# A change to a kernel

A Trainium2 kernel in raw Bass. Each change is traced through the code before it is run; then its result is given, and at the end why.

## The inputs

The reference program's inputs, by name, type and shape:

~~~text
x: float32 [2, 512, 128]
cond_1024: float32 [2, 128]
mask_BxSxSx11_ik0: int32 [2, 512, 512, 11]
L0_cond_W_self: float32 [128, 256]
L0_cond_b_self: float32 [128]
L0_cond_w_bias: float32 [11]
L0_cond_b_bias: float32 []
L0_cond_Wq: float32 [2, 128, 128]
L0_cond_bq: float32 [2, 128]
L0_cond_Wk: float32 [2, 128, 128]
L0_cond_bk: float32 [2, 128]
L0_cond_Wout: float32 [2, 16, 8, 128]
L0_cond_bout: float32 [2, 128]
L1_cond_W_ada: float32 [128, 768]
L1_cond_b_ada: float32 [768]
L1_cond_scale1: float32 [128]
L1_cond_W_qkv: float32 [128, 384]
L1_cond_b_qkv: float32 [384]
L1_cond_W_out: float32 [128, 128]
L1_cond_b_out: float32 [128]
L1_cond_scale2: float32 [128]
L1_cond_W_ff1: float32 [128, 512]
L1_cond_b_ff1: float32 [512]
L1_cond_W_ff2: float32 [512, 128]
L1_cond_b_ff2: float32 [128]
L2_cond_Wm: float32 [128, 768]
L2_cond_bm: float32 [768]
L2_cond_Lam_re: float32 [32]
L2_cond_Lam_im: float32 [32]
L2_cond_B_re: float32 [32, 128]
L2_cond_B_im: float32 [32, 128]
L2_cond_C_re: float32 [128, 32]
L2_cond_C_im: float32 [128, 32]
L2_cond_D_diag: float32 [128]
L2_cond_log_step: float32 [32]
L2_cond_Wc: float32 [128, 256]
L2_cond_bc: float32 [256]
L2_cond_W1: float32 [128, 512]
L2_cond_b1: float32 [512]
L2_cond_W2: float32 [512, 128]
L2_cond_b2: float32 [128]
L3_cond_g1: float32 [128]
L3_cond_g2: float32 [128]
L3_cond_w_qkv: float32 [128, 384]
L3_cond_b_qkv: float32 [384]
L3_cond_w_ao: float32 [128, 128]
L3_cond_b_ao: float32 [128]
L3_cond_w_fc: float32 [128, 1024]
L3_cond_b_fc: float32 [1024]
L3_cond_w_fo: float32 [512, 128]
L3_cond_b_fo: float32 [128]
L3_cond_w_t1: float32 [128, 256]
L3_cond_b_t1: float32 [256]
L3_cond_w_t2: float32 [128, 512]
L3_cond_b_t2: float32 [512]
~~~

## The kernel

This version passes the check below. Parts that the changes do not touch are left out, as marked.

~~~python
from contextlib import ExitStack
import concourse.bass as bass
from concourse import mybir
F32 = mybir.dt.float32
BF16 = mybir.dt.bfloat16
I32 = mybir.dt.int32
ALU = mybir.AluOpType
ACT = mybir.ActivationFunctionType
X_AXIS = mybir.AxisListType.X
P = 128
B, T, D = 2, 512, 128
NB = T // P
# ... lines 13 to 17 left out
RC = HC * M0
RLAST = H0 * M0 - 2 * RC
D1 = D // H1
D3 = D // H3
PAD = 32
# ... lines 23 to 28 stand in the diff
ROUND12 = 1.5 * 2.0 ** 11
TWO_PI = 6.283185307179586
TURN = (6.28125, 0.0019350051879882812, 3.0199159819e-07)
W0 = dict(ident=P, ones=P, wsv=P, wsq=P, wq=2 * P, wk=2 * P, wo=2 * P, kmask0=H0 * M0, vmask0=NC0 * P,
          bself=1, bq0=2, bk0=2, bout0=2, cond=2)
# ... lines 34 to 40 left out
def build_program(nc, w0, w1, w2, w3, rows, xt_in, adj_in, out, q_scr, k_scr):
    with ExitStack() as ctx:
        sems = {}
        def sem(name):
            if name not in sems:
                sems[name] = ctx.enter_context(nc.semaphore(name))
            return sems[name]
        def sb(name, shape, dt=F32):
            return ctx.enter_context(nc.sbuf_tensor(name, shape, dt))
        def arena(name, words):
            return [sb(name, [P, words]), 0]
        def carve(a, shape, dt=F32):
            n = 1
            for k in shape[1:]:
                n *= k
            words = n if dt in (F32, I32) else n // 2
            v = a[0][0:shape[0], a[1]:a[1] + words]
            a[1] += words
            if dt is not F32:
                v = v.bitcast(dt)
            names = "abcd"[:len(shape) - 1]
            if len(names) > 1:
                v = v.rearrange(f"p ({' '.join(names)}) -> p {' '.join(names)}",
                                **{c: k for c, k in zip(names, shape[1:])})
            return v
        packed = {}
        tiles = {}
        for tag, spec in (("w0", W0), ("w1", W1), ("w2", W2), ("w3", W3), ("rw", ROWS)):
            n = sum(spec.values())
# ... lines 70 to 76 left out
        ident, ones = W("ident"), W("ones")
        attn = arena("attn", 23 * 1024)
        early = arena("early", 4 * 1024)
        mlp = arena("mlp", 4 * B * T)
        gT = carve(mlp, [P, 4, B * T])
# ... lines 82 to 121 left out
        X = sb("X", [P, NT, P])
# ... lines 123 to 134 left out
        attn[1] = 0
        v1 = carve(attn, [P, NT, H1, PAD])
# ... lines 137 to 143 left out
        rc1 = sb("rc1", [P, 2, H1])
        attn[1] = 0
        v3 = carve(attn, [P, NIT, NB, G3, PAD])
        qa = [carve(attn, [P, G3, T], BF16) for j in range(2)]
        ka = [carve(attn, [P, G3, T], BF16) for j in range(2)]
# ... lines 149 to 165 stand in the diff
        er = carve(attn, [P, T])
        ei = carve(attn, [P, T])
        tA = carve(attn, [P, T])
        tB = carve(attn, [P, T])
        uw = carve(attn, [P, T])
# ... lines 171 to 177 left out
        attn[1] = tail
        sg3 = carve(attn, [P, 2, T])
        PP = [ctx.enter_context(nc.psum_tensor(f"pp{j}", [P, 2, 512], F32)) for j in range(4)]
        def bank(k):
            return PP[k // 2][:, k % 2, :]
        block = ctx.enter_context(nc.Block())
        pe, dve, act, pool = nc.tensor, nc.vector, nc.scalar, nc.gpsimd
        def tile_cols(i):
            return slice(i * P, (i + 1) * P)
        def half(b):
            return slice(b * T, (b + 1) * T)
        def btiles(b):
            return slice(b * NB, (b + 1) * NB)
        @block.sync
        def _(sp):
            sp.dma_start(tiles["w0"][:, :], w0).then_inc(sem("ld_w0"), 16)
# ... lines 194 to 237 stand in the diff
                  .then_inc(sem("st_out"), 16)
            sp.wait_ge(sem("st_out"), 32)
        freed = {}
        def claim(eng, k, name, value):
# ... lines 242 to 245 left out
        def _(eng):
            def mm(o, l, r, start=True, stop=True):
                return pe.matmul(o, l, r, start=start, stop=stop)
            eng.wait_ge(sem("ld_w0"), 16)
            eng.wait_ge(sem("ld_xT"), 16)
            for b in range(B):
                claim(eng, 6 + b, "keep", b + 1)
                mm(bank(6 + b)[0:1, :], ones[:, 0:1], xT[:, half(b)]).then_inc(sem("rowsum"), 1)
            claim(eng, 5, "qrow", 1)
            for b in range(B):
                last = mm(bank(5)[0:1, b * P:(b + 1) * P], W("cond")[:, b:b + 1], W("wsq"))
            last.then_inc(sem("qrow_mm"), 1)
            for b in range(B):
                claim(eng, b, "sfT", b + 1)
                mm(bank(b), W("wsv"), xT[:, half(b)], True, False)
                eng.wait_ge(sem("keep"), b + 1)
                eng.wait_ge(sem("qrow"), 1)
                mm(bank(b), qrow[:, b * P:(b + 1) * P], keep[:, half(b)], False, True).then_inc(sem("sf_mm"), 1)
            for b in range(B):
                eng.wait_ge(sem("sfT"), b + 1)
                for d in range(2):
                    n = 2 * b + d
                    claim(eng, 2 + n, "qhT", n + 1)
                    mm(bank(2 + n), W("wq")[:, tile_cols(d)], sfT[:, half(b)]).then_inc(sem("qh_mm"), 1)
            claim(eng, 6, "kblk", 4)
            for b in range(B):
                for d in range(2):
                    n = 2 * b + d
                    mm(bank(6)[:, 32 * n:32 * n + M0], W("wk")[:, tile_cols(d)], sfT[:, b * T:b * T + M0])\
                        .then_inc(sem("kh_mm"), 1)
            for b in range(B):
                eng.wait_ge(sem("kvrep"), b + 1)
                for d in range(2):
                    n = 2 * b + d
                    claim(eng, 4 + n, "vblk", n + 1)
                    for c in range(NC0):
                        last = mm(bank(4 + n)[0:RC, c * P:(c + 1) * P],
                                  kvrep[b][:, HC * c:HC * c + HC, :].rearrange("p h m -> p (h m)"),
                                  W("wo")[:, tile_cols(d)])
                    last.then_inc(sem("vf_mm"), 1)
            def l0_scores(g):
                b, d, h = g // 4, (g // 2) % 2, g % 2
                pr = PP[g % 2]
# ... lines 289 to 292 left out
                for t in range(2):
                    i = b * NB + 2 * h + t
                    last = mm(pr[:, t, 0:H0 * M0], qhT[d][:, tile_cols(i)],
                              kblk[2 * b + d][:, :, :].rearrange("p h m -> p (h m)"))
                last.then_inc(sem("s0_mm"), 1)
            def l0_turn(g):
                pr = PP[2 + g % 2]
# ... lines 300 to 302 left out
                for t in range(2):
                    for c in range(NC0):
                        n = RC if c < 2 else RLAST
                        last = pe.transpose(pr[0:n, t, c * P:(c + 1) * P],
                                            w0p[:, g % 4, t, c * RC:c * RC + n], ident)
                last.then_inc(sem("w0_tr"), 1)
            def l0_out(b):
# ... lines 310 to 312 left out
                for d in range(2):
                    eng.wait_ge(sem("vblk"), 2 * b + d + 1)
                    for c in range(NC0):
                        n = RC if c < 2 else RLAST
                        last = mm(bank(k), vblk[2 * b + d][0:n, c, :], w0T[2 * b + d][0:n, c, :],
                                  d == 0 and c == 0, d == 1 and c == NC0 - 1)
                last.then_inc(sem("o0_mm"), 1)
            def l0_back(b):
# ... lines 321 to 323 left out
                for w in range(NB):
                    last = pe.transpose(bank(k)[:, tile_cols(w)], xoT[:, tile_cols(b * NB + w)], ident)
# ... lines 326 to 341 left out
            for b in range(B):
                claim(eng, 5 + b, "gate", b + 1)
                mm(bank(5 + b)[:, 0:2 * P], bc_silu[:, b, :], W("wgate1"))
                mm(bank(5 + b)[:, 2 * P:4 * P], bc_cond[:, b, :], W("wgate2")).then_inc(sem("gate_mm"), 1)
# ... lines 346 to 359 left out
            def norm_turn(n):
                for b in range(B):
                    claim(eng, 4 + b, "hT", 2 * n + b + 1)
                    eng.wait_ge(sem("xn"), NT * n + NB * (b + 1))
                    for w in range(NB):
                        last = pe.transpose(bank(4 + b)[:, tile_cols(w)], xn[:, b * NB + w, :], ident)
                    last.then_inc(sem("norm_tr"), 1)
            def mlp_up(n, w):
                for b in range(B):
                    eng.wait_ge(sem("hT"), 2 * (3 if n else 1) + b + 1)
                    for c in range(4):
                        k = 4 * b + c
                        claim(eng, k % 4, "gT", 8 * n + k + 1)
                        mm(bank(k % 4), w[:, tile_cols(c)], hT[:, half(b)]).then_inc(sem("up_mm"), 1)
            def mlp_down(n, w):
                for b in range(B):
                    claim(eng, 6 + b, "xr", 2 * {0: 1, 1: 3, 2: 5}[n] + b + 1)
                    eng.wait_ge(sem("gT"), 8 * n + 4 * b + 4)
                    for wt in range(NB):
                        for c in range(4):
                            last = mm(bank(6 + b)[:, tile_cols(wt)], gT[:, c, tile_cols(b * NB + wt)], w(b, c),
                                      c == 0, c == 3)
                    last.then_inc(sem("down_mm"), 1)
            def qkv(n, w):
                for i in range(NT):
# ... lines 385 to 387 left out
                    mm(bank(6 + i % 2)[:, 0:3 * P], hT[:, tile_cols(i)], w).then_inc(sem("qkv_mm"), 1)
            norm_turn(0)
            qkv(0, W("wqkv1"))
            def l1_qkT(w):
                claim(eng, 6, "qkT1", w + 1)
                eng.wait_ge(sem("rope"), w // NB + 1)
                for j in range(2):
                    last = pe.transpose(bank(6)[:, tile_cols(j)], qk[:, w, j * P:(j + 1) * P], ident)
                last.then_inc(sem("qkT_mm"), 1)
            def l1_scores(w):
# ... lines 398 to 400 left out
                for j in range(2):
                    last = mm(PP[w % 2][:, j, :], qkT1[:, w % 2, 0:P],
                              kb1[:, w % 2, 4 * j:4 * j + 4, :].rearrange("p h k -> p (h k)"))
                last.then_inc(sem("s1_mm"), 1)
            def l1_turn(w):
# ... lines 406 to 408 left out
                for h in range(H1):
                    last = pe.transpose(PP[2][:, h // 4, tile_cols(h % 4)], p1[:, w % 2, h, :], ident)
                last.then_inc(sem("p1_tr"), 1)
            def l1_values(w):
# ... lines 413 to 416 left out
                for h in range(H1):
                    g = h % 4
                    last = mm(bank(6)[PAD * g:PAD * g + PAD, tile_cols(h // 4)], v1[:, w, h, :], pT1[:, w % 2, h, :])
                last.then_inc(sem("pv1_mm"), 1)
            def l1_tokens(w):
                claim(eng, 7, "otok1", w + 1)
                eng.wait_ge(sem("os1"), w + 1)
                for j in range(2):
                    last = pe.transpose(bank(7)[:, tile_cols(j)], os1[:, w % 2, j, :], ident)
# ... lines 426 to 433 left out
                if 0 <= k - 3 < NT:
                    l1_values(k - 3)
                if 0 <= k - 4 < NT:
                    l1_tokens(k - 4)
# ... lines 438 to 444 stand in the diff
                for b in range(B):
                    claim(eng, 2 + b, "xr", 2 * (4 if n else 0) + b + 1)
                    eng.wait_ge(sem("oT"), 2 * n + b + 1)
                    for wt in range(NB):
                        last = mm(bank(2 + b)[:, tile_cols(wt)], oT[:, tile_cols(b * NB + wt)], w(b))
# ... lines 450 to 458 left out
            pe.transpose(bank(0)[:, 0:P], bbar[:, :], ident).then_inc(sem("bbar_tr"), 1)
# ... lines 460 to 463 left out
            for b in range(B):
                eng.wait_ge(sem("hT"), 2 * 2 + b + 1)
                for j in range(2):
                    last = mm(bank(2 + j)[64 * b:64 * b + 64, :], bbT[:, 64 * j:64 * j + 64], hT[:, half(b)])
# ... lines 468 to 470 left out
            for b in range(B):
                claim(eng, 6 + b, "xr", 2 * 2 + b + 1)
                for wt in range(NB):
                    o = bank(6 + b)[:, tile_cols(wt)]
                    mm(o, uw[:, tile_cols(wt)], cga[:, b, :], True, False)
                    mm(o, uw2[:, tile_cols(wt)], cgb[:, b, :], False, False)
                    last = mm(o, hT[:, tile_cols(b * NB + wt)], dg[:, b, :], False, True)
# ... lines 478 to 484 left out
            for b in range(B):
                for j in range(2):
                    n = 2 * b + j
                    claim(eng, n, "res3", n + 1)
                    eng.wait_ge(sem("rope3"), b + 1)
                    for wt in range(NB):
                        last = pe.transpose(bank(n)[:, tile_cols(wt)], qk[:, b * NB + wt, j * P:(j + 1) * P], ident)
                    last.then_inc(sem("qkT3_mm"), 1)
# ... lines 493 to 568 stand in the diff
            for b in range(B):
                eng.wait_ge(sem("hT"), 2 * 5 + b + 1)
                for c in range(4):
                    k = 4 * b + c
                    claim(eng, 2 * (k % 2), "gT", 16 + k + 1)
                    claim(eng, 2 * (k % 2) + 1, "sg3", k + 1)
                    mm(bank(2 * (k % 2) + 1), W("wfc")[:, tile_cols(4 + c)], hT[:, half(b)]).then_inc(sem("fc_mm"), 1)
                    mm(bank(2 * (k % 2)), W("wfc")[:, tile_cols(c)], hT[:, half(b)]).then_inc(sem("fc_mm"), 1)
            mlp_down(2, lambda b, c: W("wfo")[:, tile_cols(c)])
        @block.scalar
        def _(eng):
            eng.dma_start(xT[:, :], xt_in).then_inc(sem("ld_xT"), 16)
            eng.dma_start(adj[0][:, :], adj_in[0]).then_inc(sem("ld_adj0"), 16)
            eng.dma_start(tiles["rw"][:, :], rows.to_broadcast([P, sum(ROWS.values())])).then_inc(sem("ld_rows"), 16)
            eng.dma_start(tiles["w1"][:, :], w1).then_inc(sem("ld_w1"), 16)
            def ident_act(o, i, bias=None, scale=None):
# ... lines 585 to 587 left out
                if scale is not None:
                    kw["scale"] = scale
# ... lines 590 to 593 left out
            act.copy(qrow[:, :], bank(5)[0:1, 0:2 * P]).then_inc(sem("qrow"), 1)
# ... lines 595 to 604 left out
            def l0_exp(g):
                eng.wait_ge(sem("sub0"), g + 1)
                act.activation(w0p[:, g % 4, :, :], w0p[:, g % 4, :, :], ACT.Exp).then_inc(sem("exp0"), 1)
            def l0_evac(g):
                b, d, h = g // 4, (g // 2) % 2, g % 2
                dst = w0T[2 * b + d]
                cols = slice(2 * h * P, 2 * h * P + 2 * P)
                pr = PP[2 + g % 2]
                eng.wait_ge(sem("w0_tr"), g + 1)
                act.copy(dst[:, 0:2, cols].rearrange("r c (t q) -> r t c q", t=2),
                         pr[0:RC, :, 0:2 * P].rearrange("r t (c q) -> r t c q", c=2)).then_inc(sem("w0T"), 1)
                act.copy(dst[0:RLAST, 2, cols].rearrange("r (t q) -> r t q", t=2),
                         pr[0:RLAST, :, 2 * P:3 * P]).then_inc(sem("w0T"), 1)
            def x0_evac(b):
                eng.wait_ge(sem("l0_back"), b + 1)
                act.copy(X[:, btiles(b), :].rearrange("p w f -> p (w f)"), bank(5 + 2 * b)).then_inc(sem("x0"), 1)
# ... lines 621 to 640 left out
            def oT_evac(n):
                for b in range(B):
                    eng.wait_ge(sem("oT_mm"), 2 * n + b + 1)
                    act.copy(oT[:, half(b)], bank(b)).then_inc(sem("oT"), 1)
            norm_evac(0)
            for k in range(NT + 3):
                w = k
                if w < NT:
# ... lines 649 to 652 left out
                    act.copy(qkT1[:, w % 2, :], bank(6)[:, 0:2 * P]).then_inc(sem("qkT1"), 1)
                w = k - 2
                if 0 <= w < NT:
# ... lines 656 to 658 left out
                    act.copy(pT1[:, w % 2, :, :].rearrange("p h q -> p (h q)"),
                             PP[2][:, :, :].rearrange("p a q -> p (a q)")).then_inc(sem("pT1"), 1)
                w = k - 3
                if 0 <= w < NT:
# ... lines 663 to 665 left out
                    act.copy(os1[:, w % 2, :, :].rearrange("p a q -> p (a q)"), bank(6)[:, 0:2 * P])\
                       .then_inc(sem("os1"), 1)
                w = k - 1
                if 0 <= w < NT:
                    eng.wait_ge(sem("sub1"), w + 1)
                    act.activation(p1[:, w % 2, :, :], p1[:, w % 2, :, :], ACT.Exp, scale=float(D1) ** -0.5)\
# ... lines 672 to 675 left out
            act.activation(col[:, 0:1], W("log_step"), ACT.Exp).then_inc(sem("dt"), 1)
            eng.wait_ge(sem("rho_in"), 1)
            act.activation(col[:, 2:3], col[:, 1:2], ACT.Exp).then_inc(sem("rho"), 1)
            eng.wait_ge(sem("turns"), 1)
            act.activation(ei[:, :], tA[:, :], ACT.Sin, scale=TWO_PI).then_inc(sem("rot"), 1)
            eng.wait_ge(sem("turns"), 2)
            act.activation(er[:, :], tB[:, :], ACT.Sin, scale=-TWO_PI, bias=W("halfpi")).then_inc(sem("rot"), 1)
            eng.wait_ge(sem("bbar_tr"), 1)
            act.copy(bbT[:, :], bank(0)[:, 0:P]).then_inc(sem("bbT"), 1)
            norm_evac(2)
            norm_evac(3)
            mlp_act(1, W("bff1_2"))
            norm_evac(4)
            for n in range(2 * B):
                eng.wait_ge(sem("qkT3_mm"), n + 1)
# ... lines 691 to 717 stand in the diff
                c = k % 4
                eng.wait_ge(sem("fc_mm"), 2 * k + 1)
                if k >= 2:
                    eng.wait_ge(sem("gT"), 16 + k - 1)
                act.activation(sg3[:, k % 2, :], bank(2 * (k % 2) + 1), ACT.Silu, bias=W("bfc")[:, 4 + c:5 + c])\
                   .then_inc(sem("sg3"), 1)
        @block.gpsimd
        def _(eng):
            def tt(o, a, b, op):
                return pool.tensor_tensor(o, a, b, op)
            pool.memset(ms3[:, 3:, :], 0.0).then_inc(sem("ms3_pad"), 1)
            pool.memset(mhalf[:, :], -0.5).then_inc(sem("mhalf"), 1)
            eng.wait_ge(sem("ld_w0"), 16)
            pool.tensor_copy(bc_cond[:, :, :], W("cond").unsqueeze(2).to_broadcast([P, B, P])).then_inc(sem("bcast"), 1)
            eng.wait_ge(sem("silu_c"), 1)
            pool.tensor_copy(bc_silu[:, :, :], silu_c[:, :].unsqueeze(2).to_broadcast([P, B, P])).then_inc(sem("bcast"), 1)
            for b in range(B):
                eng.wait_ge(sem("sfT"), b + 1)
                pool.tensor_copy(kvrep[b][:, :, :],
                                 sfT[:, b * T:b * T + M0].unsqueeze(1).to_broadcast([P, NC0 * HC, M0]))\
                    .then_inc(sem("kvrep"), 1)
            def l0_tiles(src, g):
                b, d, h = g // 4, (g // 2) % 2, g % 2
                i = b * NB + 2 * h
                return src[:, d, i * M0:(i + 2) * M0].rearrange("p (t m) -> p t m", t=2).unsqueeze(2)\
                    .to_broadcast([P, 2, H0, M0])
# ... lines 744 to 749 left out
            def l0_norm(g):
                eng.wait_ge(sem("rs0"), g + 1)
                v = w0p[:, g % 4, :, :].rearrange("p t (h m) -> p (t h) m", m=M0)
                tt(v, v, rs0[:, g % 4, :].unsqueeze(2).to_broadcast([P, 2 * H0, M0]), ALU.mult)\
# ... lines 754 to 759 left out
            pool.memset(v1[:, :, :, D1:PAD], 0.0).then_inc(sem("ones_v"), 1)
# ... lines 761 to 766 left out
            def gcols(b, j, n=None):
                g = gate[:, b, j * P:(j + 1) * P]
                return g if n is None else g.unsqueeze(1).to_broadcast([P, n, P])
# ... lines 770 to 773 left out
            def residual(n, bias):
                use = {0: 0, 1: 1, 2: 3, 3: 4, 4: 5}[n]
                for b in range(B):
# ... lines 777 to 780 left out
                    tt(Xb[:, btiles(b), :], X[:, btiles(b), :], bias(b).unsqueeze(1).to_broadcast([P, NB, P]), ALU.add)\
# ... lines 782 to 791 left out
            for w in range(NT):
# ... lines 793 to 795 left out
                tt(kb1[:, w % 2, :, :], qkT1[:, w % 2, P:2 * P].unsqueeze(1).to_broadcast([P, H1, P]),
                   W("kmask1").unsqueeze(2).to_broadcast([P, H1, P]), ALU.mult).then_inc(sem("kb1"), 1)
# ... lines 798 to 810 left out
            pool.memset(v3[:, :, :, :, D3:PAD], 0.0).then_inc(sem("ones_v"), 1)
            eng.wait_ge(sem("ones_v"), 3)
            pool.memset(v3[:, :, :, :, D3:D3 + 1], 1.0).then_inc(sem("ones_v"), 1)
            eng.wait_ge(sem("ones_v"), 4)
            for j in range(2):
                pool.memset(qa[j][64:P, :, :], 0.0).then_inc(sem("zero3"), 1)
                pool.memset(ka[j][64:P, :, :], 0.0).then_inc(sem("zero3a"), 1)
            eng.wait_ge(sem("zero3a"), 2)
            for j in range(2):
                pool.memset(ka[j][AUG:AUG + 3, :, :], 1.0).then_inc(sem("zero3"), 1)
            eng.wait_ge(sem("zero3"), 4)
            pool.tensor_copy(identb[:, :], ident).then_inc(sem("identb"), 1)
# ... lines 823 to 828 left out
            for n in range(2 * B):
                eng.wait_ge(sem("split2"), n + 1)
                tt(split[:, n, 2, :], res3[:, n, :], split[:, n, 1, :], ALU.subtract).then_inc(sem("split3"), 1)
            def values(it, par):
                if not (isinstance(it, int) and it < 2):
                    eng.wait_ge(sem("pv3_mm"), it * 2 - 2)
                pool.tensor_copy(vg[par][:, :, :, :].rearrange("p w h c -> p (w h c)"),
                                 v3[:, :, :, :, :].rearrange("p i w h c -> p (i w h c)")[:, bass.ds(it * 512, 512)])\
                    .then_inc(sem("vg"), 1)
# ... lines 838 to 847 left out
        def _(eng):
            def tt(o, a, b, op):
                return dve.tensor_tensor(o, a, b, op)
# ... lines 851 to 855 left out
            for d in range(2):
                a = adj[d][:, :].rearrange("p (n l) -> p n l", l=L)
                eng.wait_ge(sem(f"ld_adj{d}"), 16)
                dve.tensor_reduce(msum[:, d, :], a, X_AXIS, ALU.add).then_inc(sem("msum"), 1)
# ... lines 860 to 866 left out
                dve.tensor_reduce(mbias[:, d, :], adj_w[:, :, :], X_AXIS, ALU.add).then_inc(sem("mbias"), 1)
# ... lines 868 to 899 left out
            def l0_max(g):
                eng.wait_ge(sem("add0"), g + 1)
                dve.tensor_reduce(mx0[:, g % 4, :], flat(g), X_AXIS, ALU.max).then_inc(sem("mx0"), 1)
# ... lines 903 to 905 left out
            def l0_sum(g):
                eng.wait_ge(sem("exp0"), g + 1)
                dve.tensor_reduce(sm0[:, g % 4, :], flat(g), X_AXIS, ALU.add).then_inc(sem("sm0"), 1)
# ... lines 909 to 919 left out
            def modulation():
# ... lines 921 to 926 left out
                tt(modc[:, :, :], bank(4)[:, 0:24].rearrange("p (j b) -> p j b", b=B),
                   W("bmod").unsqueeze(2).to_broadcast([P, 12, B]), ALU.add).then_inc(sem("modc"), 1)
# ... lines 929 to 935 left out
                tt(modd[:, :, :], bank(7)[:, 0:8].rearrange("p (j b) -> p j b", b=B),
                   W("bmodd").unsqueeze(2).to_broadcast([P, 4, B]), ALU.add).then_inc(sem("modd"), 1)
# ... lines 938 to 965 left out
            def ssm_tables():
# ... lines 967 to 1017 left out
                for b in range(B):
# ... lines 1019 to 1021 left out
                    stt(dg[:, b, :], ident, W("dcol"), g, ALU.mult, ALU.mult).then_inc(sem("cg"), 1)
# ... lines 1023 to 1073 left out
            for b in range(B):
# ... lines 1075 to 1079 left out
                tt(r1, v, W("cos1").unsqueeze(1).to_broadcast([P, n, D1]), ALU.mult).then_inc(sem("rope_t"), 1)
                tt(r2[:, :, 0:hd], v[:, :, hd:D1], W("sin1")[:, 0:hd].unsqueeze(1).to_broadcast([P, n, hd]), ALU.mult)\
                    .then_inc(sem("rope_t"), 1)
                tt(r2[:, :, hd:D1], v[:, :, 0:hd], W("sin1")[:, hd:D1].unsqueeze(1).to_broadcast([P, n, hd]), ALU.mult)\
# ... lines 1084 to 1086 left out
            for k in range(NT + 3):
                w = k
                if w < NT:
                    eng.wait_ge(sem("s1_mm"), w + 1)
                    s = PP[w % 2][:, :, :].rearrange("p a (h k) -> p (a h) k", k=P)
                    dve.tensor_reduce(mx1[:, w % 2, :], s, X_AXIS, ALU.max).then_inc(sem("mx1"), 1)
# ... lines 1093 to 1095 left out
                    tt(p1[:, w % 2, :, :], s, mx1[:, w % 2, :].unsqueeze(2).to_broadcast([P, H1, P]), ALU.subtract)\
                        .then_inc(sem("sub1"), 1)
                w = k - 3
                if 0 <= w < NT:
                    eng.wait_ge(sem("ot1_mm"), w + 1)
                    o = bank(7)[:, 0:2 * P].rearrange("p (h c) -> p h c", c=PAD)
                    dve.reciprocal(rc1[:, w % 2, :], o[:, :, D1]).then_inc(sem("rc1"), 1)
                    eng.wait_ge(sem("rc1"), w + 1)
                    tt(otok[:, w, :].rearrange("p (h c) -> p h c", c=D1), o[:, :, 0:D1],
                       rc1[:, w % 2, :].unsqueeze(2).to_broadcast([P, H1, D1]), ALU.mult).then_inc(sem("otok1"), 1)
# ... lines 1106 to 1118 left out
            dve.tensor_tensor_scan(xs[:, :], col[:, 2:3].to_broadcast([P, T]), uw[:, :], 0.0, ALU.mult, ALU.add)\
# ... lines 1120 to 1127 left out
            for i in range(NT):
# ... lines 1129 to 1131 left out
                tt(v3[:, btiles(b), w, :, 0:D3],
                   bank(6 + i % 2)[:, 2 * P:3 * P].rearrange("p (g h c) -> p g h c", g=NG3, h=G3),
                   W("rqkv3")[:, 2 * P:3 * P].rearrange("p (g h c) -> p g h c", g=NG3, h=G3), ALU.add)\
                    .then_inc(sem("vv"), 1)
            for b in range(B):
                eng.wait_ge(sem("qk"), NT + NB * (b + 1))
                v = qk[:, btiles(b), :].rearrange("p w (r c) -> p (w r) c", c=G3)
                r1 = rt1[:, btiles(b), :].rearrange("p w (r c) -> p (w r) c", c=G3)
                r2 = rt2[:, btiles(b), :].rearrange("p w (r c) -> p (w r) c", c=G3)
                n = NB * 64
                tt(r1, v, W("cos3").unsqueeze(2).to_broadcast([P, n, G3]), ALU.mult).then_inc(sem("rope_t3"), 1)
                for e in range(2):
                    tt(r2[:, e:n:2, :], v[:, 1 - e:n:2, :],
                       W("sin3")[:, e:n:2].unsqueeze(2).to_broadcast([P, n // 2, G3]), ALU.mult)\
                        .then_inc(sem("rope_t3"), 1)
                eng.wait_ge(sem("rope_t3"), 3 * (b + 1))
                tt(v, r1, r2, ALU.add).then_inc(sem("rope3"), 1)
# ... lines 1149 to 1187 stand in the diff
                b, c = k // 4, k % 4
                eng.wait_ge(sem("fc_mm"), 2 * k + 2)
                eng.wait_ge(sem("sg3"), k + 1)
                dve.scalar_tensor_tensor(out=gT[:, c, half(b)], in0=bank(2 * (k % 2)), scalar=W("bfc")[:, c:c + 1],
                                         in1=sg3[:, k % 2, :], op0=ALU.add, op1=ALU.mult).then_inc(sem("gT"), 1)
# ... lines 1193 to 1208 left out
def _layout(inp):
# ... lines 1210 to 1220 left out
    z["ident"], z["ones"] = np.eye(P), np.ones((P, P))
# ... lines 1222 to 1264 left out
    own = (p[:, None] // 64 == np.arange(B)[None, :])
    z["sign1"] = own * np.where(q % 2 == 0, 2.0, -2.0)[:, None]
    z["sign2"] = own * -2.0
# ... lines 1268 to 1270 left out
    hd, g, c = np.meshgrid(np.arange(D3), np.arange(NG3), np.arange(G3), indexing="ij")
    perm = np.empty(P, int)
    perm[(g * 32 + hd * G3 + c).ravel()] = ((g * G3 + c) * D3 + hd).ravel()
# ... lines 1274 to 1296 left out
def kernel(**inputs):
# ... lines 1298 to 1305 left out
    q_scr = nc.dram_tensor("q_scr", (NIT, 3, 32, T), BF16, kind="Internal").ap()
    k_scr = nc.dram_tensor("k_scr", (NIT, 5, 32, T), BF16, kind="Internal").ap()
# ... lines 1308 to 1311 left out
~~~

## The check

Each version is built for the chip and then run in the instruction-level simulator with its race detector on. The run must end, and the outputs must be finite and agree with the reference within bounds. A version can fail by a data race, a semaphore race, a deadlock, NaN or inf, wrong values, a read of memory that it has not written, or a refusal by the build. The simulator fills memory that was never written with NaN and refuses most reads of bytes that still belong to an earlier tile. The race detector takes semaphore waits and drains, with what follows from them, as order. Queue order serves between TensorE's matmuls and transposes, except in the row-tile case below; on another engine it does not order a compute instruction's write after an earlier compute instruction's read, whatever the distance. It also counts as data races, when nothing orders them, two engines on one PSUM bank and 32-partition quadrant, reads included; two matmuls from different row tiles of one tiling mode into one bank and quadrant; and two Pool instructions in which different Q7 cores both read or both write the same 16 partitions, the cores being counted from each operand's start partition. A wait on an engine's compute instruction covers its earlier compute instructions. Most reads of SBUF or PSUM bytes last written under another tensor's name are refused, padding included.

## Change 1, to the kernel above

~~~diff
--- before.py
+++ after.py
@@ -23,6 +23,8 @@
 G3 = 4
 NG3 = H3 // G3
 NIT = B * NG3
+UNITS = 2 * NIT
+NROW = 9 * D3
 AUG = 96
 NEG = -9000000000000000.0
 ROUND = 1.5 * 2.0 ** 23
@@ -149,17 +151,17 @@
         split = carve(attn, [P, 2 * B, 3, T], BF16)
         res3 = carve(attn, [P, 2 * B, T])
         tail = attn[1]
-        p3 = carve(attn, [P, 2, G3, 2, T])
+        p3 = carve(attn, [P, 2, 2, NB, T])
         o3 = carve(attn, [P, NB, NIT, G3 * D3])
         mlp[1] = 0
         vg = [carve(mlp, [P, NB, G3, PAD]) for j in range(2)]
-        os3 = carve(mlp, [P, T])
-        nm3 = sb("nm3", [P, G3 * NB])
-        nr3 = sb("nr3", [P, G3 * NB])
-        ms3 = sb("ms3", [P, P // (G3 * NB), G3 * NB], BF16)
-        mT3 = sb("mT3", [3 * G3 * NB, P], BF16)
+        os3 = carve(mlp, [P, 2, T // 2])
+        nm3 = sb("nm3", [P, 2, 2 * NB])
+        nr3 = sb("nr3", [P, 2 * NB])
+        ms3 = sb("ms3", [P, P // (2 * NB), 2 * NB], BF16)
+        mT3 = sb("mT3", [3 * 2 * NB, 2, P], BF16)
         identb = sb("identb", [P, P], BF16)
-        rc3 = sb("rc3", [P, NB, G3])
+        rc3 = sb("rc3", [P, NB, 2])
         attn[1] = tail
         rt1 = carve(attn, [P, NT, 2 * P])
         rt2 = carve(attn, [P, NT, 2 * P])
@@ -194,44 +196,50 @@
             sp.dma_start(adj[1][:, :], adj_in[1]).then_inc(sem("ld_adj1"), 16)
             sp.dma_start(tiles["w2"][:, :], w2).then_inc(sem("ld_w2"), 16)
             sp.dma_start(tiles["w3"][:, :], w3).then_inc(sem("ld_w3"), 16)
-            for b in range(B):
-                sp.wait_ge(sem("split3"), 2 * b + 1)
-                for g in range(NG3):
-                    sp.dma_start(q_scr[b * NG3 + g].rearrange("i p t -> p i t"),
-                                 split[32 * g:32 * g + 32, 2 * b, :, :]).then_inc(sem("st_q"), 16)
-                sp.wait_ge(sem("split3"), 2 * b + 2)
-                for g in range(NG3):
-                    it = b * NG3 + g
-                    sp.dma_start(k_scr[it, 0:3].rearrange("i p t -> p i t"),
-                                 split[32 * g:32 * g + 32, 2 * b + 1, :, :]).then_inc(sem("st_q"), 16)
-                    sp.dma_start(k_scr[it, 3:5].rearrange("i p t -> p i t"),
-                                 split[32 * g:32 * g + 32, 2 * b + 1, 0:2, :]).then_inc(sem("st_q"), 16)
-            def load(it, par):
-                for s in range(3):
-                    qsrc = q_scr[bass.ds(it, 1)].rearrange("a i (d c) t -> (a i d) (c t)", c=G3)
-                    ksrc = k_scr[bass.ds(it, 1), s:s + 3].rearrange("a i (d c) t -> (a i d) (c t)", c=G3)
-                    r = slice(24 * s, 24 * s + 24)
-                    sp.dma_start(qa[par][r, :, :].rearrange("p c t -> p (c t)"), qsrc).then_inc(sem(f"ld_qa{par}"), 16)
-                    sp.dma_start(ka[par][r, :, :].rearrange("p c t -> p (c t)"), ksrc).then_inc(sem(f"ld_qa{par}"), 16)
-            def maxima(it, par):
-                sp.wait_ge(sem("mT3"), it + 1)
-                for i in range(3):
-                    sp.dma_start(qa[par][AUG + i:AUG + i + 1, :, :].rearrange("p c (w t) -> p (c w) t", w=NB),
-                                 mT3[16 * i:16 * i + 16, :]).then_inc(sem(f"ld_m{par}"), 16)
+            def store(n):
+                b, scr = n // 2, k_scr if n % 2 else q_scr
+                for part in range(5 if n % 2 else 3):
+                    sp.wait_ge(sem(f"split{part % 3 + 1}"), n + 1)
+                    sp.dma_start(scr[b * NG3:(b + 1) * NG3, part, :, :], split[:, n, part % 3, :])\
+                      .then_inc(sem(f"st_qk{b}"), 16)
+            def load(u, par, hp):
+                step_q = q_scr.rearrange("n i (d c) t -> (n i d) (c t)", c=G3)
+                step_k = k_scr.rearrange("n i (d c) t -> (n i d) (c t)", c=G3)
+                half_row = slice(hp * 2 * T, (hp + 1) * 2 * T)
+                heads = slice(2 * hp, 2 * hp + 2)
+                it = (u - hp) // 2 if isinstance(u, int) else u
+                qs = step_q[bass.ds(it * (3 * D3), 3 * D3), half_row]
+                ks = step_k[bass.ds(it * (5 * D3), 3 * D3), half_row]
+                row = G3 * T
+                sp.dma_start(qa[par][0:NROW, heads, :].rearrange("p c t -> p (c t)"),
+                             qs.unsqueeze(0).to_broadcast([3, 3 * D3, 2 * T])).then_inc(sem(f"ld_q{par}{hp}"), 16)
+                sp.dma_start(ka[par][0:NROW, heads, :].rearrange("p c t -> p (c t)"),
+                             bass.AP(ks.tensor, ks.offset, [[D3 * row, 3], [row, 3 * D3], [1, 2 * T]]))\
+                  .then_inc(sem(f"ld_q{par}{hp}"), 16)
+            def maxima(u, par, hp):
+                sp.wait_ge(sem("mT3"), u + 1)
+                sp.dma_start(qa[par][AUG:AUG + 3, 2 * hp:2 * hp + 2, :].rearrange("p c t -> p (c t)"), mT3[:, hp, :])\
+                  .then_inc(sem(f"ld_m{par}{hp}"), 16)
             sp.wait_ge(sem("zero3"), 4)
-            sp.wait_ge(sem("st_q"), 16 * 3 * NG3 * 1 + 16 * 3 * NG3)
-            load(0, 0)
-            maxima(0, 0)
-            load(1, 1)
+            store(0)
+            store(1)
+            sp.wait_ge(sem("st_qk0"), 16 * 8)
+            for u in range(4):
+                load(u, u // 2, u % 2)
+            store(2)
+            store(3)
+            maxima(0, 0, 0)
+            maxima(1, 0, 1)
+            def slot(u, it, par, hp):
+                sp.wait_ge(sem("st3"), u * 4 + 4)
+                load(it + 2, par, hp)
+                maxima(u + 2, 1 - par, hp)
+            sp.wait_ge(sem("st_qk1"), 16 * 8)
             with sp.Fori(0, NIT // 2 - 1) as pair:
-                it = pair * 2
-                maxima(it + 1, 1)
-                sp.wait_ge(sem("st3"), it * 16 + 16)
-                load(it + 2, 0)
-                maxima(it + 2, 0)
-                sp.wait_ge(sem("st3"), it * 16 + 32)
-                load(it + 3, 1)
-            maxima(NIT - 1, 1)
+                for j in range(4):
+                    slot(pair * 4 + j, pair * 2 + j // 2, j // 2, j % 2)
+            maxima(UNITS - 2, 1, 0)
+            maxima(UNITS - 1, 1, 1)
             for b in range(B):
                 sp.wait_ge(sem("xr"), 2 * 5 + b + 1)
                 sp.dma_start(out[:, b * T:(b + 1) * T], X[:, btiles(b), :].rearrange("p w f -> p (w f)"))\
@@ -438,7 +446,7 @@
             def out_proj(n, src, w):
                 for b in range(B):
                     claim(eng, b, "oT", 2 * n + b + 1)
-                    eng.wait_ge(sem("otok1" if n == 0 else "otok3"), NB * (b + 1))
+                    eng.wait_ge(sem("otok1" if n == 0 else "otok3"), NB * (b + 1) if n == 0 else NIT * (b + 1))
                     for wt in range(NB):
                         last = pe.transpose(bank(b)[:, tile_cols(wt)], src(b, wt), ident)
                     last.then_inc(sem("oT_mm"), 1)
@@ -493,76 +501,88 @@
             eng.wait_ge(sem("res3"), 4)
             eng.wait_ge(sem("vv"), 2 * NT)
             eng.wait_ge(sem("hT"), 2 * 4 + 2)
-            def l3_score(it, par, s):
-                h, w = s // NB, s % NB
-                eng.wait_ge(sem("max3"), it * 16 + (s - 1)) if not (isinstance(it, int) and it * 16 + s - 1 <= 0) else None
-                mm(bank(s % 2), qa[par][0:AUG, h, tile_cols(w)], ka[par][0:AUG, h, :]).then_inc(sem("s3_mm"), 1)
-            def l3_pair(it, par, s):
-                p, h = s // G3, s % G3
-                if s >= 2:
-                    eng.wait_ge(sem("exp3"), it * 8 + (s - 1))
+            def l3_score(u, par, hp, j):
+                h, w = 2 * hp + j // NB, j % NB
+                if not (isinstance(u, int) and u * 8 + j < 2):
+                    eng.wait_ge(sem("max3"), u * 8 + (j - 1))
+                mm(bank(j % 2), qa[par][0:AUG, h, tile_cols(w)], ka[par][0:AUG, h, :]).then_inc(sem("s3_mm"), 1)
+            def l3_pair(u, par, hp, s):
+                h = 2 * hp + s // 2
+                if not (isinstance(u, int) and u * 4 + s < 2):
+                    eng.wait_ge(sem("exp3"), u * 4 + (s - 1))
                 for t in range(2):
-                    last = mm(PP[1 + s % 2][:, t, :], ka[par][:, h, tile_cols(2 * p + t)], qa[par][:, h, :])
-                    if t == 0:
-                        last.then_inc(sem("st3"), 1)
+                    last = mm(PP[1 + s % 2][:, t, :], ka[par][:, h, tile_cols(2 * (s % 2) + t)], qa[par][:, h, :])
                 last.then_inc(sem("st3"), 1)
-            def l3_values(it, par, p):
-                eng.wait_ge(sem("exp3"), it * 8 + 4 * p + 4)
-                if p == 0:
-                    eng.wait_ge(sem("vg"), it + 1)
-                for t in range(2):
-                    for h in range(G3):
-                        last = mm(bank(6)[PAD * h:PAD * h + PAD, :], vg[par][:, 2 * p + t, h, :], p3[:, p, h, t, :],
-                                  p == 0 and t == 0, p == 1 and t == 1)
-                last.then_inc(sem("pv3_mm"), 1)
-            def l3_turn_max(it):
-                eng.wait_ge(sem("ms3"), it + 1)
-                if not (isinstance(it, int) and it == 0):
-                    eng.wait_ge(sem("otok3"), it)
-                pe.transpose(bank(7)[:, 0:P // 2].bitcast(BF16), ms3[:, :, :].rearrange("p i n -> p (i n)"),
+            def l3_values(u, par, hp, k):
+                if k == 0:
+                    eng.wait_ge(sem("exp3"), u * 4 + 4)
+                    eng.wait_ge(sem("vg"), (u // 2 if isinstance(u, int) else l3_it["values"]) + 1)
+                    if not (isinstance(u, int) and u == 0):
+                        eng.wait_ge(sem("os3"), u)
+                for e in range(2):
+                    for h in range(2):
+                        strip = PAD * (2 * e + h)
+                        last = mm(bank(6)[strip:strip + PAD, hp * 2 * P:(hp + 1) * 2 * P]
+                                  .rearrange("p (w q) -> p w q", w=2),
+                                  vg[par][:, k, 2 * hp + h, :],
+                                  p3[:, hp, h, k, :].rearrange("p (w e q) -> p e w q", e=2, w=2)[:, e, :, :],
+                                  k == 0, k == NB - 1)
+                if k == NB - 1:
+                    last.then_inc(sem("pv3_mm"), 1)
+            def l3_turn_max(u):
+                eng.wait_ge(sem("ms3"), u + 1)
+                pe.transpose(bank(7)[:, 2 * P:2 * P + P // 2].bitcast(BF16), ms3[:, :, :].rearrange("p i n -> p (i n)"),
                              identb[:, :]).then_inc(sem("m3_tr"), 1)
-            def l3_tokens(it):
-                eng.wait_ge(sem("os3"), it + 1)
-                for w in range(NB):
-                    last = pe.transpose(bank(7)[:, tile_cols(w)], os3[:, tile_cols(w)], ident)
+            def l3_tokens(u, hp):
+                eng.wait_ge(sem("os3"), u + 1)
+                if not (isinstance(u, int) and u >= UNITS - 3):
+                    eng.wait_ge(sem("mT3"), u + 4)
+                else:
+                    eng.wait_ge(sem("otok3"), u)
+                for w in range(2):
+                    last = pe.transpose(bank(7)[:, tile_cols(w)], os3[:, hp, tile_cols(w)], ident)
                 last.then_inc(sem("ot3_mm"), 1)
-            def l3_step(it, par, ahead):
-                eng.wait_ge(sem(f"ld_m{par}"), (it // 2 if isinstance(it, int) else it_half(it)) * 48 + 48)
+            def l3_slot(u, par, hp, ready, own=True, ahead=True, turn=True, values=True, tokens=True):
+                if own:
+                    eng.wait_ge(sem(f"ld_m{par}{hp}"), 16 * ready)
                 if ahead:
-                    eng.wait_ge(sem(f"ld_qa{1 - par}"), nxt_loads(it, par))
-                for s in range(8):
-                    l3_pair(it, par, s)
+                    eng.wait_ge(sem(f"ld_q{1 - par}{hp}"), 32 * (ready + par))
+                for s in range(4):
+                    if own:
+                        l3_pair(u, par, hp, s)
                     if ahead:
-                        l3_score(it + 1, 1 - par, 2 * s)
-                        l3_score(it + 1, 1 - par, 2 * s + 1)
-                    if s == 5:
-                        l3_values(it, par, 0)
-                l3_values(it, par, 1)
-                l3_tokens(it)
-                if ahead:
-                    eng.wait_ge(sem("mT3"), it + 1)
-                    l3_turn_max(it + 1)
-            pair_of = {}
-            def it_half(it):
-                return pair_of["now"]
-            def nxt_loads(it, par):
-                if isinstance(it, int):
-                    return ((it + 1) // 2 + 1) * 96
-                return (pair_of["now"] + (2 if par else 1)) * 96
+                        l3_score(u + 2, 1 - par, hp, 2 * s)
+                        l3_score(u + 2, 1 - par, hp, 2 * s + 1)
+                    for k in ((), (0,), (1, 2), (3,))[s] if values else ():
+                        l3_values(u - 1, par if hp else 1 - par, 1 - hp, k)
+                    if s == 0 and turn:
+                        l3_turn_max(u + 1)
+                    if s == 2 and tokens:
+                        l3_tokens(u - 2, hp)
             eng.wait_ge(sem("identb"), 1)
             eng.wait_ge(sem("ms3_pad"), 1)
-            eng.wait_ge(sem("ld_qa0"), 96)
-            for s in range(16):
-                l3_score(0, 0, s)
-            l3_turn_max(0)
+            eng.wait_ge(sem("ld_q00"), 32)
+            for j in range(8):
+                l3_score(0, 0, 0, j)
+            eng.wait_ge(sem("ld_q01"), 32)
+            for j in range(8):
+                if j == 4:
+                    l3_turn_max(0)
+                l3_score(1, 0, 1, j)
+            l3_slot(0, 0, 0, 1, values=False, tokens=False)
+            l3_slot(1, 0, 1, 1, tokens=False)
+            l3_it = {}
             with eng.Fori(0, NIT // 2 - 1) as pair:
-                pair_of["now"] = pair
-                l3_step(pair * 2, 0, True)
-                l3_step(pair * 2 + 1, 1, True)
-            l3_step(NIT - 2, 0, True)
-            l3_step(NIT - 1, 1, False)
-            eng.wait_ge(sem("max3"), 16 * NIT)
-            eng.wait_ge(sem("exp3"), 8 * NIT)
+                for j in range(4):
+                    u, par = pair * 4 + (2 + j), 1 - j // 2
+                    l3_it["values"] = pair * 2 + (1 + j) // 2
+                    l3_slot(u, par, j % 2, pair + (1 + j // 2))
+            l3_slot(UNITS - 2, 1, 0, NIT // 2, ahead=False)
+            l3_slot(UNITS - 1, 1, 1, NIT // 2, ahead=False, turn=False)
+            l3_slot(UNITS, 0, 0, 0, own=False, ahead=False, turn=False)
+            l3_tokens(UNITS - 1, 1)
+            eng.wait_ge(sem("max3"), 8 * UNITS)
+            eng.wait_ge(sem("exp3"), 4 * UNITS)
             freed.clear()
             out_proj(1, lambda b, wt: o3[:, wt, b * NG3:(b + 1) * NG3, :].rearrange("p g f -> p (g f)"), lambda b: W("wao"))
             norm_turn(5)
@@ -691,27 +711,38 @@
                 act.copy(split[:, n, 0, :], bank(n)).then_inc(sem("split1"), 1)
                 eng.wait_ge(sem("res3"), n + 1)
                 act.copy(split[:, n, 1, :], res3[:, n, :]).then_inc(sem("split2"), 1)
-            def l3_exp(it, s):
-                p, h = s // G3, s % G3
-                eng.wait_ge(sem("st3"), it * 16 + 2 * s + 2)
-                act.activation(p3[:, p, h, :, :], PP[1 + s % 2][:, :, :], ACT.Exp, scale=float(D3) ** -0.5)\
-                   .then_inc(sem("exp3"), 1)
-            def l3_mT(it):
-                eng.wait_ge(sem("m3_tr"), it + 1)
-                if not (isinstance(it, int) and it == 0):
-                    eng.wait_ge(sem("st3"), it * 16)
-                act.copy(mT3[:, :], bank(7)[0:3 * 16, 0:P // 2].bitcast(BF16)).then_inc(sem("mT3"), 1)
-            def l3_step(it, ahead):
-                for s in range(8):
-                    l3_exp(it, s)
-                eng.wait_ge(sem("pv3_mm"), it * 2 + 2)
-                act.copy(os3[:, :], bank(6)).then_inc(sem("os3"), 1)
-                if ahead:
-                    l3_mT(it + 1)
-            l3_mT(0)
-            with eng.Fori(0, NIT - 1) as it:
-                l3_step(it, True)
-            l3_step(NIT - 1, False)
+            def l3_exp(u, hp, s):
+                eng.wait_ge(sem("st3"), u * 4 + s + 1)
+                if s == 0 and not (isinstance(u, int) and u < 2):
+                    eng.wait_ge(sem("pv3_mm"), u - 1)
+                act.activation(p3[:, hp, s // 2, 2 * (s % 2):2 * (s % 2) + 2, :], PP[1 + s % 2][:, :, :], ACT.Exp,
+                               scale=float(D3) ** -0.5).then_inc(sem("exp3"), 1)
+            def l3_mT(u, hp):
+                eng.wait_ge(sem("m3_tr"), u + 1)
+                act.copy(mT3[:, hp, :], bank(7)[0:3 * 2 * NB, 2 * P:2 * P + P // 2].bitcast(BF16))\
+                    .then_inc(sem("mT3"), 1)
+            def l3_out(u, hp):
+                eng.wait_ge(sem("pv3_mm"), u + 1)
+                if not (isinstance(u, int) and u < 2):
+                    eng.wait_ge(sem("ot3_mm"), u - 1)
+                act.copy(os3[:, hp, :], bank(6)[:, hp * 2 * P:(hp + 1) * 2 * P]).then_inc(sem("os3"), 1)
+            def l3_slot(u, hp, turn=True, values=True):
+                l3_exp(u, hp, 0)
+                if turn:
+                    l3_mT(u + 1, 1 - hp)
+                for s in range(1, 4):
+                    l3_exp(u, hp, s)
+                if values:
+                    l3_out(u - 1, 1 - hp)
+            l3_mT(0, 0)
+            l3_slot(0, 0, values=False)
+            l3_slot(1, 1)
+            with eng.Fori(1, NIT - 1) as it:
+                l3_slot(it * 2, 0)
+                l3_slot(it * 2 + 1, 1)
+            l3_slot(UNITS - 2, 0)
+            l3_slot(UNITS - 1, 1, turn=False)
+            l3_out(UNITS - 1, 1)
             oT_evac(1)
             norm_evac(5)
             for k in range(8):
@@ -1149,39 +1180,50 @@
             for n in range(2 * B):
                 eng.wait_ge(sem("split1"), n + 1)
                 tt(res3[:, n, :], bank(n), split[:, n, 0, :], ALU.subtract).then_inc(sem("res3"), 1)
-            def l3_maxima(it, s):
-                h, w = s // NB, s % NB
-                eng.wait_ge(sem("s3_mm"), it * 16 + s + 1)
-                dve.tensor_reduce(nm3[:, s:s + 1], bank(s % 2), X_AXIS, ALU.max, negate=True).then_inc(sem("max3"), 1)
-            def l3_split_max(it):
-                eng.wait_ge(sem("max3"), it * 16 + 16)
-                if not (isinstance(it, int) and it == 0):
-                    eng.wait_ge(sem("m3_tr"), it)
-                dve.tensor_copy(ms3[:, 0, :], nm3[:, :]).then_inc(sem("ms3_t"), 1)
-                eng.wait_ge(sem("ms3_t"), it * 3 + 1)
-                tt(nr3[:, :], nm3[:, :], ms3[:, 0, :], ALU.subtract).then_inc(sem("ms3_t"), 1)
-                eng.wait_ge(sem("ms3_t"), it * 3 + 2)
+            def l3_maxima(u, hp, j):
+                eng.wait_ge(sem("s3_mm"), u * 8 + j + 1)
+                dve.tensor_reduce(nm3[:, hp, j:j + 1], bank(j % 2), X_AXIS, ALU.max, negate=True)\
+                    .then_inc(sem("max3"), 1)
+            def l3_split_max(u, hp):
+                eng.wait_ge(sem("max3"), u * 8 + 8)
+                if not (isinstance(u, int) and u == 0):
+                    eng.wait_ge(sem("m3_tr"), u)
+                dve.tensor_copy(ms3[:, 0, :], nm3[:, hp, :]).then_inc(sem("ms3_t"), 1)
+                eng.wait_ge(sem("ms3_t"), u * 3 + 1)
+                tt(nr3[:, :], nm3[:, hp, :], ms3[:, 0, :], ALU.subtract).then_inc(sem("ms3_t"), 1)
+                eng.wait_ge(sem("ms3_t"), u * 3 + 2)
                 dve.tensor_copy(ms3[:, 1, :], nr3[:, :]).then_inc(sem("ms3_t"), 1)
-                eng.wait_ge(sem("ms3_t"), it * 3 + 3)
+                eng.wait_ge(sem("ms3_t"), u * 3 + 3)
                 tt(ms3[:, 2, :], nr3[:, :], ms3[:, 1, :], ALU.subtract).then_inc(sem("ms3"), 1)
-            def l3_tokens(it):
-                eng.wait_ge(sem("ot3_mm"), it + 1)
-                o = bank(7).rearrange("p (w h c) -> p w h c", w=NB, h=G3)
+            def l3_tokens(u):
+                eng.wait_ge(sem("ot3_mm"), u + 1)
+                o = bank(7)[:, 0:2 * P].rearrange("p (w h c) -> p w h c", w=NB, h=2)
                 dve.reciprocal(rc3[:, :, :], o[:, :, :, D3]).then_inc(sem("rc3"), 1)
-                eng.wait_ge(sem("rc3"), it + 1)
-                tt(o3[:, :, :, :].rearrange("p w i f -> p w (i f)")[:, :, bass.ds(it * (G3 * D3), G3 * D3)]
-                   .rearrange("p w (h c) -> p w h c", h=G3),
-                   o[:, :, :, 0:D3], rc3[:, :, :].unsqueeze(3).to_broadcast([P, NB, G3, D3]), ALU.mult)\
+                eng.wait_ge(sem("rc3"), u + 1)
+                tt(o3[:, :, :, :].rearrange("p w i f -> p w (i f)")[:, :, bass.ds(u * (2 * D3), 2 * D3)]
+                   .rearrange("p w (h c) -> p w h c", h=2),
+                   o[:, :, :, 0:D3], rc3[:, :, :].unsqueeze(3).to_broadcast([P, NB, 2, D3]), ALU.mult)\
                     .then_inc(sem("otok3"), 1)
-            for s in range(16):
-                l3_maxima(0, s)
-            l3_split_max(0)
-            with eng.Fori(0, NIT - 1) as it:
-                for s in range(16):
-                    l3_maxima(it + 1, s)
-                l3_split_max(it + 1)
-                l3_tokens(it)
-            l3_tokens(NIT - 1)
+            def l3_slot(u, hp, ahead=True, tokens=True):
+                if ahead:
+                    for j in range(8):
+                        if j == 6 and tokens:
+                            l3_tokens(u - 2)
+                        l3_maxima(u + 2, hp, j)
+                    l3_split_max(u + 2, hp)
+                else:
+                    l3_tokens(u - 2)
+            for u in range(2):
+                for j in range(8):
+                    l3_maxima(u, u, j)
+                l3_split_max(u, u)
+            l3_slot(0, 0, tokens=False)
+            l3_slot(1, 1, tokens=False)
+            with eng.Fori(1, NIT - 1) as it:
+                l3_slot(it * 2, 0)
+                l3_slot(it * 2 + 1, 1)
+            for u in range(UNITS - 2, UNITS + 2):
+                l3_slot(u, u % 2, ahead=False)
             add_residual(4, ("proj_mm", 2), 2)
             norm(5, False)
             for k in range(8):
~~~

### Trace

1. The hunks in order.
- Constants: adds `UNITS = 2 * NIT` and `NROW = 9 * D3`.
- Buffers: `p3`, `os3`, `nm3`, `nr3`, `ms3`, `mT3`, `rc3` are reshaped for half-groups (two heads).
- Sync queue: new `store`, `load`, `maxima`, `slot`, with semaphores `st_qk{b}`, `ld_q{par}{hp}`, `ld_m{par}{hp}`.
- `out_proj`: new `otok3` count.
- TensorE: a pipeline over units u; scores in banks 0/1, pairs in 2-5, values in 6, tokens and maxima in 7.
- ScalarE: exp, `mT3` and `os3` per unit.
- VectorE: maxima, split and tokens per unit.

2. Constants. The old `slice(24 * s, 24 * s + 24)` gives 3·D3 = 24, so D3 = 8, H3 = 16, NG3 = 4, NIT = 8, UNITS = 16, NROW = 72. `p3` stays at 8192 words and `os3` at 512. `mT3` grows by 256 bytes per partition and `rc3` shrinks, so space is no concern.

3. Stores. `split[:, n, part % 3, :]` is [128, 512], going to `scr[b*4:(b+1)*4, part]` as [4, 32, 512]; element order puts partition 32g+p at (g, p). Parts 0, 1, 2 wait `split1`, `split2`, `split3`; K parts 3 and 4 reuse 0 and 1. Eight stores per batch give 128, matching `16 * 8`. Does the shape difference stop the build? The passing `maxima` sent [16, 128] to a [1, 16, 128] view, so equal shapes are not demanded; elements here are equal in number.

4. Loads. `step_k` rows are it·40 + i·8 + d. The hand-built pattern `[[D3 * row, 3], [row, 3 * D3], [1, 2 * T]]` reaches at most row 16+23 = 39 within the group: part s+i for block s, as before. Q is repeated three times. Columns `half_row` are the two heads of hp. Does `ks.offset` carry the loop value? An AP holds its start in `offset`; nothing printed says it is dropped. It remains a residual risk.

5. Who frees qa and ka? Sync waits `st3 >= u*4+4`, the last pair of unit u; that covers TensorE's earlier scores of u. `load(it + 2, par, hp)` then refills only that hp. Rows 64 up were zeroed before `zero3 >= 4`. Trips: slots u = 0..11 load units 4..15 and issue maxima 2..13; maxima 0, 1 and 14, 15 stand outside. Batch 1 groups are read only after `st_qk1 >= 128`.

6. Counts on TensorE. For j = 0, pair = 0: u = 2, par 1, ready 1, so `ld_m10 >= 16`; ahead waits `ld_q00 >= 64`, its second load. For j = 2: u = 4, par 0, ready 2, ahead `ld_q10 >= 64`. At pair = 2, j = 3: u = 13, par 0, ready 4, ahead `ld_q11 >= 128`, the fourth load. Slots 14 and 15 use ready 4. Values at u = 2..5 use it = 0, 1, 1, 2 (`(1 + j) // 2`), the floor of (u-1)/2. Slot 16 has values(15, par 1, hp 1) and tokens(14). All agree.

7. Layout of the maxima. `nm3[:, hp, j]` has j = h·4+w; transposed rows are i·8+j, 24 in all. `mT3[:, hp, :]` as 24·128 fills three rows of 1024 in order (h, w, q), which is `qa[AUG:AUG+3, 2hp:2hp+2, :]`. The padding `ms3[:, 3:, :]` is set by Pool and awaited through `ms3_pad`.

8. Removed wait: ScalarE's old `st3 >= it * 16` guarded rewriting `mT3`. Can l3_mT(u) overwrite bytes maxima(u-2) still reads? l3_mT(u) follows l3_exp(u-1, 0), which waited `st3 >= 4(u-1)+1`. TensorE reached that pair after slot u-2 waited `ld_m` for unit u-2. The DMA has completed. For u = 2, slot 0 waited `ld_m00 >= 16`; closed.

9. Bank 7 has three users.
- turn_max(u+1) in slot u waits `ms3 >= u+2`. VectorE's split(u+1) comes after its tokens(u-3), so that reader is finished. ScalarE's mT(u) is finished because slot u began with `ld_m` of u, issued after `mT3 >= u+1`.
- tokens(v) in slot v+2 waits `mT3 >= v+4`, so mT(v+3) has finished reading columns 256-319; tokens(v-1) on VectorE preceded split(v+3), which turn_max(v+3) awaited.
- End: tokens(12) waits `mT3 >= 16`; tokens 13, 14, 15 wait `otok3 >= 13, 14, 15`, and slot 15's `ld_m11` covers mT(15).

The Trainium skill's PSUM page calls any two engines on one bank and quadrant a collision, reads included; ScalarE's read of mT(v+3) precedes PE tokens(v), and VectorE's read of tokens(v) precedes turn_max(v+4). No overlap remains.

10. Bank 6. Each strip `PAD * (2 * e + h)` is one quadrant, starting at k = 0 and ending at k = 3. The first-flag clears bits across the whole bank in that quadrant (the Trainium skill, PSUM page), so must the other half be closed? Values(v) first waits `os3 >= v`: the previous half is finished and copied. Groups never interleave within a quadrant. Output columns (w, q) with strip (e, h) become after transpose w·128 + e·64 + h·32 + c, which VectorE views as block 2w+e, h, c. `p3` splits T as (w e q), so the token block is 2w+e. `o3` offset 16u is it·32 + hp·16. Right.

11. `p3` reuse: exp(u, 0) waits `pv3_mm >= u-1`, thus values(u-2) on the same hp. Banks 2-5: pair waits `exp3 >= 4u+s-1`, two back. Banks 0/1: `max3 >= 8u+j-1`, two back; maxima wait `s3_mm`. `os3`: `ot3_mm >= u-1` frees the same hp. Pool's unchanged `pv3_mm >= it*2 - 2` still means both units of it-2, since the count is one per unit and two per group.

12. Same-engine reuse on VectorE. `nm3`: both readers in split(u) are awaited by `ms3_t`. `nr3` and `ms3`: split(u+1) waits `m3_tr >= u+1`, which followed `ms3 >= u+1`. `rc3`: is the read in tokens(u) ordered before the reciprocal of tokens(u+1)? PE tokens(u+1) waits `mT3 >= u+5`, hence split(u+4), issued after tokens(u) in slot u+2; at the end `otok3 >= u+1`. Ordered.

13. Deadlock. PE slot u needs ld_m(u): mT(u) sits in ScalarE slot u-1 after exp 0, needing pair 0 and turn_max(u) of PE slot u-1, needing split(u) from scores in slot u-2. VectorE takes tokens(u-4) before maxima j = 6; PE issues tokens at s = 2 before scores 6, 7 at s = 3. `os3 >= u-3` comes from ScalarE slot u-3. The prologue has turn_max(0) at j = 4 of unit 1, before split(1) waits `m3_tr >= 1`; maxima(1) needs mT(1), reached once slot 0 starts. Every need points to earlier work. No cycle.

14. Tail. `otok3` reaches 16, awaited as 8 and 16; `max3 >= 128` and `exp3 >= 64` match 8·16 and 4·16. Banks 6/7 are free by `otok3 >= 16` and the `os3` wait in tokens(15). `claim`'s body is left out, but those waits stand by themselves.

15. Weighing: no fault was found. The riskiest access is ScalarE's rewrite of `mT3` without its former wait, closed by the `ld_m` wait at the start of each TensorE slot. What remains is the builder's treatment of the reshaped DMAs and of the hand-built AP's offset. The forecast is a pass.

Verdict before the run: it passes the check (chance of passing: 80 in 100).

### Result

The version passed the check.

## Why change 1 passed

A near version deadlocked:

~~~text
DeadlockException: Deadlock detected!
simulate(): machine quiescent with 13 timeline(s) still parked — deadlock:
  Core 0: PE waits for DVE, DVE waits for PE.
  The program has branches, so an instruction said to be still to come may never run.
  Core 0: PE is stuck at I-1197 (Matmult, kernel.py:536): otok3 (Sem202) is 0 and must be >= 1. DVE I-3129 (TensorTensor, kernel.py:883) would add 1, but comes 10 instructions after I-3111, where DVE is stuck; 5 more instructions would add to it.
[cut]
~~~

From that version to this one:

~~~diff
--- before.py
+++ after.py
@@ -532,6 +532,4 @@
             def l3_turn_max(u):
                 eng.wait_ge(sem("ms3"), u + 1)
-                if not (isinstance(u, int) and u <= 2):
-                    eng.wait_ge(sem("otok3"), u - 2)
                 pe.transpose(bank(7)[:, 2 * P:2 * P + P // 2].bitcast(BF16), ms3[:, :, :].rearrange("p i n -> p (i n)"),
                              identb[:, :]).then_inc(sem("m3_tr"), 1)
~~~

Bank 7 was the tightest place. `l3_turn_max(u)` may write it only after VectorE has read the last token block written there. In TensorE's order that block is unit u-4's, because the slot that runs `l3_turn_max(u)` at `s == 0` issues tokens(u-3) only at `s == 2`. `eng.wait_ge(sem("ms3"), u + 1)` gives the order: in VectorE's slot u-2, `l3_tokens(u - 4)` precedes `l3_split_max(u)`, and a wait on an engine's compute instruction covers its earlier compute instructions.

The near version also waited for `otok3` at `u - 2`, which means tokens(u-3). On the first loop trip, slot 2 runs `l3_turn_max(3)`, which needs `otok3` to be 1. The message says exactly that: PE stuck, `otok3` 0, must be >= 1. The increment comes from VectorE's `l3_tokens(0)`, which waits for `ot3_mm`; TensorE issues that transpose later in the same slot. TensorE has then issued only scores 0 and 1 of unit 4, so VectorE is likely parked in the maxima of unit 4, before its tokens(0). Neither queue can advance.

The rule comes from the code and the message: a wait must not name work that the same in-order queue issues only after it. The passing version drops the wait and loses no order.

On a chip. No chip run of this version is shown, and a pass in the simulator leaves that open.

The trace in hindsight. The forecast was right. Step 9 decided it, with `ms3 >= u+2` placing VectorE's tokens(u-3) before turn_max(u+1). Step 13 holds too: in TensorE slot u-2, `l3_tokens(u - 4)` waits `os3` for u-3, and `l3_out(u - 4)` supplies it at the end of ScalarE slot u-3, so no cycle follows. The pass settles the doubts left in steps 3, 4 and 15 about the reshaped DMAs and `ks.offset`, as far as build and simulator go. Step 14 left `claim` unseen but did not rest on it.

To carry over. When a software pipeline shares one PSUM bank between two kinds of TensorE write, check that each wait names a read whose producing instruction is issued earlier on that same queue, and whether a wait already there orders the read.
